# Layer 1 selective scan: per-band split of the decay floor between the scalar and vector engines, with the vector engine's band loop unrolled

A Trainium2 kernel in raw Bass, reviewed for correctness before it was run.

## The reference

~~~python
import numpy as np
import jax
import jax.numpy as jnp
def _softmax(x, axis=-1):
    return jax.nn.softmax(x, axis=axis)
def _gelu(x):
    return jax.nn.gelu(x, approximate=True)
def _silu(x):
    return jax.nn.silu(x)
def _sigmoid(x):
    return jax.nn.sigmoid(x)
def _layernorm(x, axis=-1, eps=1e-5):
    m = jnp.mean(x, axis=axis, keepdims=True)
    v = jnp.var(x, axis=axis, keepdims=True)
    return (x - m) / jnp.sqrt(v + eps)
def _scatter_add(tgt, idx, src, axis=0):
    return tgt.at[idx].add(src)
def _segment_sum(src, seg, n):
    return jax.ops.segment_sum(src, seg, n)
kernel_name = 'mk_conv_seq_d2_conv_nchw96_679cf8'
def setup_inputs(seed: int = 0):
    np.random.seed(seed)
    _w = jnp.asarray
    def _rec_inputs():
        import jax
        import jax.numpy as jnp
        _gk = jax.random.key(seed)
        x = 7.572e-06 + 1 * jax.random.normal(jax.random.fold_in(_gk, 1), (32, 96, 56, 56), jnp.float32)
        return x
    x = _rec_inputs()
    def _L0_conv_setup():
        import jax, jax.numpy as jnp
        import numpy as np
        LN_EPS = 1e-05
        key = jax.random.key(seed)
        ks = jax.random.split(key, 8)
        dim, B, H, W = (96, 32, 56, 56)
        return {'x': jax.random.normal(ks[0], (B, dim, H, W), jnp.float32), 'conv_w': jax.random.normal(ks[1], (dim, 1, 7, 7), jnp.float32) * 0.05, 'conv_b': jax.random.normal(ks[2], (dim,), jnp.float32) * 0.05, 'ln_g': jnp.ones((dim,), jnp.float32), 'ln_b': jnp.zeros((dim,), jnp.float32), 'w1': jax.random.normal(ks[3], (dim, 4 * dim), jnp.float32) * 0.05, 'b1': jax.random.normal(ks[4], (4 * dim,), jnp.float32) * 0.05, 'w2': jax.random.normal(ks[5], (4 * dim, dim), jnp.float32) * 0.05, 'b2': jax.random.normal(ks[6], (dim,), jnp.float32) * 0.05, 'layer_scale': jnp.ones((dim, 1, 1), jnp.float32)}
    _L0_conv_all = _L0_conv_setup()
    _L0_conv_in = {k: v for k, v in _L0_conv_all.items() if k in ('conv_w', 'conv_b', 'ln_g', 'ln_b', 'w1', 'b1', 'w2', 'b2', 'layer_scale', )}
    del _L0_conv_all
    def _L1_conv_setup():
        import jax, jax.numpy as jnp
        import numpy as np
        B_SZ, D, H, W = (32, 96, 64, 64)
        N = 4
        R = 6
        K = 5
        EPS = 1e-09
        LOG_EPS = float(np.log(EPS))
        def _forward(x, conv_w, conv_b, x_proj_w, dt_w, dt_b, A_logs, Ds):
            B, C, h, w = x.shape
            L = h * w
            x = jax.lax.conv_general_dilated(x, conv_w, window_strides=(1, 1), padding=((K // 2, K // 2), (K // 2, K // 2)), dimension_numbers=('NCHW', 'OIHW', 'NCHW'), feature_group_count=C)
            x = x + conv_b[None, :, None, None]
            x = jax.nn.silu(x)
            xs = x.reshape(B, C, L)
            x_dbl = jnp.einsum('kd,bdl->bkl', x_proj_w, xs)
            dts, Bs, Cs = (x_dbl[:, :R], x_dbl[:, R:R + N], x_dbl[:, R + N:])
            delta = jax.nn.softplus(jnp.einsum('dr,brl->bdl', dt_w, dts) + dt_b[None, :, None])
            A = -jnp.exp(A_logs)
            log_dA = jnp.maximum(delta[:, :, None, :] * A[None, :, :, None], LOG_EPS)
            P = jnp.exp(jnp.cumsum(log_dA, axis=-1))
            dB_u = delta[:, :, None, :] * Bs[:, None, :, :] * xs[:, :, None, :]
            hs = P * jnp.cumsum(dB_u / jnp.maximum(P, EPS), axis=-1)
            y = jnp.einsum('bdnl,bnl->bdl', hs, Cs) + xs * Ds[None, :, None]
            return y.reshape(B, C, h, w)
        key = jax.random.key(seed)
        ks = jax.random.split(key, 8)
        x = jax.random.normal(ks[0], (B_SZ, D, H, W), dtype=jnp.float32)
        conv_w = jax.random.normal(ks[1], (D, 1, K, K), dtype=jnp.float32) * (1.0 / K)
        conv_b = jax.random.normal(ks[2], (D,), dtype=jnp.float32) * 0.02
        x_proj_w = jax.random.normal(ks[3], (R + 2 * N, D), dtype=jnp.float32) * D ** (-0.5)
        dt_w = jax.random.uniform(ks[4], (D, R), dtype=jnp.float32, minval=-R ** (-0.5), maxval=R ** (-0.5))
        dt = jnp.exp(jax.random.uniform(ks[5], (D,), dtype=jnp.float32) * (np.log(0.1) - np.log(0.001)) + np.log(0.001))
        dt = jnp.clip(dt, 0.0001, None)
        dt_b = dt + jnp.log(-jnp.expm1(-dt))
        A_logs = jnp.log(jnp.broadcast_to(jnp.arange(1, N + 1, dtype=jnp.float32), (D, N)))
        Ds = jnp.ones((D,), dtype=jnp.float32)
        return {'x': x, 'conv_w': conv_w, 'conv_b': conv_b, 'x_proj_w': x_proj_w, 'dt_w': dt_w, 'dt_b': dt_b, 'A_logs': A_logs, 'Ds': Ds}
    _L1_conv_all = _L1_conv_setup()
    _L1_conv_in = {k: v for k, v in _L1_conv_all.items() if k in ('conv_w', 'conv_b', 'x_proj_w', 'dt_w', 'dt_b', 'A_logs', 'Ds', )}
    del _L1_conv_all
    return {
        "x": x,
        "L0_conv_conv_w": _L0_conv_in["conv_w"],
        "L0_conv_conv_b": _L0_conv_in["conv_b"],
        "L0_conv_ln_g": _L0_conv_in["ln_g"],
        "L0_conv_ln_b": _L0_conv_in["ln_b"],
        "L0_conv_w1": _L0_conv_in["w1"],
        "L0_conv_b1": _L0_conv_in["b1"],
        "L0_conv_w2": _L0_conv_in["w2"],
        "L0_conv_b2": _L0_conv_in["b2"],
        "L0_conv_layer_scale": _L0_conv_in["layer_scale"],
        "L1_conv_conv_w": _L1_conv_in["conv_w"],
        "L1_conv_conv_b": _L1_conv_in["conv_b"],
        "L1_conv_x_proj_w": _L1_conv_in["x_proj_w"],
        "L1_conv_dt_w": _L1_conv_in["dt_w"],
        "L1_conv_dt_b": _L1_conv_in["dt_b"],
        "L1_conv_A_logs": _L1_conv_in["A_logs"],
        "L1_conv_Ds": _L1_conv_in["Ds"],
    }
def reference(x, L0_conv_conv_w, L0_conv_conv_b, L0_conv_ln_g, L0_conv_ln_b, L0_conv_w1, L0_conv_b1, L0_conv_w2, L0_conv_b2, L0_conv_layer_scale, L1_conv_conv_w, L1_conv_conv_b, L1_conv_x_proj_w, L1_conv_dt_w, L1_conv_dt_b, L1_conv_A_logs, L1_conv_Ds):
    import jax
    import jax.numpy as jnp
    def _L0_conv_ref(x, conv_w, conv_b, ln_g, ln_b, w1, b1, w2, b2, layer_scale):
        import jax, jax.numpy as jnp
        import numpy as np
        LN_EPS = 1e-05
        dim = x.shape[1]
        h = jax.lax.conv_general_dilated(x, conv_w, window_strides=(1, 1), padding=((3, 3), (3, 3)), dimension_numbers=('NCHW', 'OIHW', 'NCHW'), feature_group_count=dim)
        h = h + conv_b[None, :, None, None]
        h = jnp.transpose(h, (0, 2, 3, 1))
        mu = jnp.mean(h, axis=-1, keepdims=True)
        var = jnp.var(h, axis=-1, keepdims=True)
        h = (h - mu) * jax.lax.rsqrt(var + LN_EPS) * ln_g + ln_b
        h = jax.nn.gelu(jnp.einsum('bhwc,cf->bhwf', h, w1) + b1, approximate=False)
        h = jnp.einsum('bhwf,fc->bhwc', h, w2) + b2
        h = jnp.transpose(h, (0, 3, 1, 2)) * layer_scale[None]
        return h + x
    def _L1_conv_ref(x, conv_w, conv_b, x_proj_w, dt_w, dt_b, A_logs, Ds):
        import jax, jax.numpy as jnp
        import numpy as np
        B_SZ, D, H, W = (32, 96, 64, 64)
        N = 4
        R = 6
        K = 5
        EPS = 1e-09
        LOG_EPS = float(np.log(EPS))
        def _forward(x, conv_w, conv_b, x_proj_w, dt_w, dt_b, A_logs, Ds):
            B, C, h, w = x.shape
            L = h * w
            x = jax.lax.conv_general_dilated(x, conv_w, window_strides=(1, 1), padding=((K // 2, K // 2), (K // 2, K // 2)), dimension_numbers=('NCHW', 'OIHW', 'NCHW'), feature_group_count=C)
            x = x + conv_b[None, :, None, None]
            x = jax.nn.silu(x)
            xs = x.reshape(B, C, L)
            x_dbl = jnp.einsum('kd,bdl->bkl', x_proj_w, xs)
            dts, Bs, Cs = (x_dbl[:, :R], x_dbl[:, R:R + N], x_dbl[:, R + N:])
            delta = jax.nn.softplus(jnp.einsum('dr,brl->bdl', dt_w, dts) + dt_b[None, :, None])
            A = -jnp.exp(A_logs)
            log_dA = jnp.maximum(delta[:, :, None, :] * A[None, :, :, None], LOG_EPS)
            P = jnp.exp(jnp.cumsum(log_dA, axis=-1))
            dB_u = delta[:, :, None, :] * Bs[:, None, :, :] * xs[:, :, None, :]
            hs = P * jnp.cumsum(dB_u / jnp.maximum(P, EPS), axis=-1)
            y = jnp.einsum('bdnl,bnl->bdl', hs, Cs) + xs * Ds[None, :, None]
            return y.reshape(B, C, h, w)
        return _forward(x, conv_w, conv_b, x_proj_w, dt_w, dt_b, A_logs, Ds)
    def _gn(v, G=32, eps=1e-5):
        B_, C_, H_, W_ = v.shape
        g = v.reshape(B_, G, C_ // G, H_, W_)
        m = jnp.mean(g, axis=(2, 3, 4), keepdims=True)
        s = jnp.var(g, axis=(2, 3, 4), keepdims=True)
        return ((g - m) / jnp.sqrt(s + eps)).reshape(v.shape)
    def _ln_c(v, eps=1e-6):
        m = jnp.mean(v, axis=1, keepdims=True)
        s = jnp.var(v, axis=1, keepdims=True)
        return (v - m) / jnp.sqrt(s + eps)
    def _ln_t(v, eps=1e-5):
        m = jnp.mean(v, axis=-1, keepdims=True)
        s = jnp.var(v, axis=-1, keepdims=True)
        return (v - m) / jnp.sqrt(s + eps)
    def _to_tokens(v):
        B_, C_, H_, W_ = v.shape
        return v.reshape(B_, C_, H_ * W_).transpose(0, 2, 1)
    def _from_tokens(t, like):
        B_, C_, H_, W_ = like.shape
        return t.transpose(0, 2, 1).reshape(B_, C_, H_, W_)
    x = _L0_conv_ref(x, L0_conv_conv_w, L0_conv_conv_b, L0_conv_ln_g, L0_conv_ln_b, L0_conv_w1, L0_conv_b1, L0_conv_w2, L0_conv_b2, L0_conv_layer_scale)
    x = _L1_conv_ref(x, L1_conv_conv_w, L1_conv_conv_b, L1_conv_x_proj_w, L1_conv_dt_w, L1_conv_dt_b, L1_conv_A_logs, L1_conv_Ds)
    return x
_drawn_inputs = setup_inputs
def setup_inputs(seed=0):
    import zlib
    import numpy as np
    out = dict(_drawn_inputs(seed))
    spreads = {'L0_conv_ln_g': (1.0, 0.2),
     'L0_conv_ln_b': (0.0, 0.3),
     'L0_conv_layer_scale': (1.0, 0.2),
     'L1_conv_Ds': (1.0, 0.2)}
    factors = {'L1_conv_conv_b': 2.892, 'L1_conv_dt_w': 4.693}
    for name, (base, spread) in spreads.items():
        noise = np.random.default_rng([zlib.crc32(name.encode()), seed]).standard_normal(out[name].shape)
        drawn = base * np.exp(spread * noise) if base else spread * noise
        out[name] = jnp.asarray(drawn.astype(out[name].dtype))
    for name, factor in factors.items():
        out[name] = (out[name] * factor).astype(out[name].dtype)
    return out
~~~

## The kernel before

This version passed the check below.

Parts that the change does not touch are left out, as marked.

~~~python
from contextlib import ExitStack
import numpy as np
import concourse.bass as bass
from concourse import mybir
F32 = mybir.dt.float32
F32R = mybir.dt.float32r
ALU = mybir.AluOpType
ACT = mybir.ActivationFunctionType
AX_X = mybir.AxisListType.X
ds = bass.ds
IMAGES, C, H, W = 32, 96, 56, 56
L = H * W
GI = 4
GROUPS = IMAGES // GI
ROWS = 2
TOK = ROWS * W
IMG_BLK = H // ROWS
BLOCKS = GI * IMG_BLK
BLKS = 4
BT = BLKS * TOK
BANDS = L // BT
UNITS = GI * BANDS
BANK = 512
CQ = 4
QUNITS = C // CQ
TW = 4
K1, PAD1 = 7, 3
COLS1 = W + 2 * PAD1
WIN1 = ROWS * COLS1
KT1 = (ROWS + K1 - 1) // ROWS
NWIN1 = (H + 2 * PAD1) // ROWS
TURNS1 = -(-NWIN1 // TW)
SLOTS1 = 6
FF = 4 * C
FT = FF // 128
FS = 2
LN_EPS = 1e-5
CHUNK = 7
CHUNKS = BLOCKS // CHUNK
K2, PAD2 = 5, 2
COLS2 = W + 2 * PAD2
WIN2 = ROWS * COLS2
KT2 = (ROWS + K2 - 1) // ROWS
NWIN2 = (H + 2 * PAD2) // ROWS
CB = 32
CBS = C // CB
TURNS2 = 2
TW2 = NWIN2 // TURNS2
SLOTS2 = 3
HALVES = 2
SLABS = 3
AHEAD = 5
ZSTEPS = 4
DA_SLOTS = 4
FLOOR_ACT = (1, 3)
N, R = 4, 6
EPS = 1e-9
TILES = GI * C // 128
STEPS = TILES * N
XB = 32
DT0 = 4 * GI
XD = N * XB
assert GI == N and DT0 + 2 * R <= XB
def window_copy(win, ps_stage, n):
    i, part = n // TURNS1, n % TURNS1
    a, z = part * TW, min((part + 1) * TW, NWIN1)
    return (win[:, :, i, a:z].rearrange("p c w -> p w c"),
            ps_stage[n % 2][0:WIN1, 0:(z - a) * C].rearrange("p (w c) -> p w c", c=C))
def layer0(nc, groups, x, t1, consts, x1):
    xrow = x.rearrange("b c h w -> (b c) (h w)")
    ximg = x.rearrange("b c h w -> (b c) h w")
    with ExitStack() as ctx:
        def sb(name, shape, dt=F32):
            return ctx.enter_context(nc.sbuf_tensor(name, shape, dt))
        def pb(name):
            return ctx.enter_context(nc.psum_tensor(name, [128, BANK], F32))
        def sem(name):
            return ctx.enter_context(nc.semaphore(name))
        ident = sb("ident1", [128, 128])
        w1 = sb("w1", [C, FF])
        w1_part = [sb(f"w1_{part}", [C, FF], F32R) for part in ("high", "low")]
        w2 = sb("w2", [128, FT, C])
        w2_part = [sb(f"w2_{part}", [128, FS, C], F32R) for part in ("high", "low")]
        b1 = sb("b1", [128, FT])
        b2 = sb("b2", [C, 1])
# ... lines 86 to 160 left out
        BORDERS = 4
        TURNS = GI * TURNS1
        TURN = {BANDS * (i - 1) + 3 + k: i * TURNS1 + 2 * k for i in range(1, GI) for k in range(TURNS1 // 2)}
        PREPARED = 5
        last = groups - 1
        @block.sync
        def _(sp):
# ... lines 168 to 183 left out
            def load_xres(f, u):
                sp.dma_start(xres[u % 2][:, :],
                             xrow[ds((f * GI + u // BANDS) * C, C), (u % BANDS) * BT:(u % BANDS + 1) * BT]
                             ).then_inc(xres_ready[u % 2], 16)
            sp.dma_start(*loads[0]).then_inc(ident_in, 16)
# ... lines 189 to 199 left out
            def group(g, more):
# ... lines 201 to 207 left out
                for u in range(UNITS):
                    if more and (u == 0 or u % BANDS == BANDS - 1) and (u + 1) // BANDS + 1 < GI:
                        i = (u + 1) // BANDS + 1
                        sp.wait_ge(win_turned, (g + 1) * TURNS + TURNS1 * i)
                        load_image(g + 1, i)
                    sp.wait_ge(x1_done, g * UNITS + u + 1)
                    sp.dma_start(x1[ds((g * GI + u // BANDS) * C, C), (u % BANDS) * BT:(u % BANDS + 1) * BT],
                                 x1o[u % 2][:, :]).then_inc(x1_stored[u % 2], 16)
                    if u + 2 < UNITS:
# ... lines 217 to 250 left out
        def _(dve):
# ... lines 252 to 254 left out
            def split_weights():
                dve.wait_ge(consts_in, 16 * 9)
                dve.wait_ge(shift_done, 1)
                nc.vector.tensor_tensor(b1[:, :], b1[:, :], ps_down[:, 0:FT], ALU.add).then_inc(prepared, 1)
                nc.vector.tensor_scalar(w1[:, :], w1[:, :], gain[:, 0:1], None, ALU.mult).then_inc(w1_scaled, 1)
                dve.wait_ge(w1_scaled, 1)
                nc.vector.tensor_copy(w1_part[0][:, :], w1[:, :]).then_inc(w1_high_ready, 1)
                dve.wait_ge(w1_high_ready, 1)
                nc.vector.tensor_tensor(w1_part[1][:, :], w1[:, :], w1_part[0][:, :], ALU.subtract).then_inc(prepared, 1)
                nc.vector.tensor_tensor(w2[:, :, :], w2[:, :, :],
                                        scale_row[:, :].unsqueeze(1).broadcast_to([128, FT, C]),
                                        ALU.mult).then_inc(w2_scaled, 1)
                nc.vector.tensor_tensor(b2[:, :], b2[:, :], scale_col[:, :], ALU.mult).then_inc(prepared, 1)
                dve.wait_ge(w2_scaled, 1)
                nc.vector.tensor_copy(w2_part[0][:, :, :], w2[:, 0:FS, :]).then_inc(w2_high_ready, 1)
# ... lines 270 to 279 left out
            def ln(g, c, step):
# ... lines 281 to 287 left out
                elif step == 1:
                    dve.wait_ge(ln_summed, n)
                    nc.vector.tensor_scalar(ln_mean[k][:, :], ln_sum[k][:, :], 1.0 / C, None,
                                            ALU.mult).then_inc(ln_mean_ready, 1)
                elif step == 2:
                    dve.wait_ge(ln_mean_ready, n)
# ... lines 294 to 302 left out
                else:
                    dve.wait_ge(rstd_ready, n)
                    nc.vector.tensor_tensor(blocks, blocks, ln_rstd[k][:, :].unsqueeze(2).broadcast_to(wide),
                                            ALU.mult).then_inc(ln_scaled, 1)
            def normed(g, u):
                dve.wait_ge(hn_high_ready, g * UNITS + u + 1)
# ... lines 309 to 424 left out
        def _(pe):
# ... lines 426 to 519 left out
            if last:
                with pe.Fori(0, last) as g:
                    group(g, True)
            group(last, False)
def layer1(nc, groups, x1, t2, consts, out):
    x1img = x1.rearrange("r (h w) -> r h w", h=H)
    with ExitStack() as ctx:
        def sb(name, shape, dt=F32):
            return ctx.enter_context(nc.sbuf_tensor(name, shape, dt))
        def pb(name):
            return ctx.enter_context(nc.psum_tensor(name, [128, BANK], F32))
        def sem(name):
            return ctx.enter_context(nc.semaphore(name))
# ... lines 533 to 540 left out
        conv_bias = sb("conv_bias", [128, TILES])
        a_neg = sb("a_neg", [128, TILES, N])
        minus_eps = sb("minus_eps", [128, 1])
        plus_eps = sb("plus_eps", [128, 1])
        zeros = sb("zeros", [128, STEPS])
        q_first = sb("q_first", [128, STEPS])
        xpad = sb("x1pad", [C, H + 2 * PAD2, COLS2])
        win = [sb(f"win2_{i}", [WIN2, CB, GI, NWIN2]) for i in range(2)]
# ... lines 549 to 556 left out
        delta = sb("delta", [128, TILES, BT])
        dxs = sb("dxs", [128, TILES, BT])
        d_a = [sb(f"d_a{i}", [128, BT]) for i in range(DA_SLOTS)]
        q = [sb(f"q{i}", [128, BT]) for i in range(2)]
        u = [sb(f"u{i}", [128, BT]) for i in range(2)]
        h = [sb(f"h{i}", [128, BT]) for i in range(2)]
        hc = [sb(f"hc{i}", [128, BT]) for i in range(2)]
        q_last = sb("q_last", [128, STEPS])
        h_last = sb("h_last", [128, STEPS])
        y = [sb(f"y{i}", [128, BT]) for i in range(2)]
        ps_front = [pb(f"ps_front{i}") for i in range(2)]
        ps_prep = [pb(f"ps_prep{i}") for i in range(2)]
        ps_b = [pb(f"ps_b{i}") for i in range(2)]
        ps_c = pb("ps_c")
        ps_y = pb("ps_y")
        consts_in = sem("consts2_in")
# ... lines 573 to 588 left out
        delta_ready = sem("delta_ready")
        dxs_ready = sem("dxs_ready")
        d_a_step = sem("d_a_step")
        d_a_ready = sem("d_a_ready")
        b_ready = sem("b_ready")
        c_ready = sem("c_ready")
        clamp_done = sem("clamp_done")
        q_done = sem("q_done")
        u_done = sem("u_done")
        gated = sem("gated")
        h_done = sem("h_done")
        hc_done = sem("hc_done")
        q_kept = sem("q_kept")
        h_kept = sem("h_kept")
        y_done = sem("y_done")
        y_kept = sem("y_kept")
# ... lines 605 to 607 left out
        CONSTS = 16 * 8
        BORDERS = 4
        PREPARED = 4 + TILES + 3
        S = BANDS * STEPS
        RUNS = BANDS * TILES
        FRONT = CBS * (GI * TURNS2 + CB // CQ)
        turns = [[("turn", cb, i, p) for i in range(GI) for p in range(TURNS2)] for cb in range(CBS)]
        units = list(turns[0])
        assert len(turns[0]) == CB // CQ
        for cb in range(CBS):
            for cu in range(CB // CQ):
                units.append(("conv", cb, cu, 0))
                if cb + 1 < CBS:
                    units.append(turns[cb + 1][cu])
        pieces = [(i, piece) for i in range(FRONT) for piece in range(1 if units[i][0] == "turn" else HALVES)]
        assert len(pieces) <= S - STEPS
        last_piece = {i: s for s, (i, _) in enumerate(pieces)}
        step_of = [s for s, (i, piece) in enumerate(pieces) if piece == 0]
        turn_unit = [units.index(("turn", k // GI, k % GI, TURNS2 - 1)) for k in range(CBS * GI)]
        conv_unit = [units.index(("conv", k // (CB // CQ), k % (CB // CQ), 0)) for k in range(QUNITS)]
        back_at = {0: range(0, 4), 1: range(4, 6), 8: range(6, 10), 9: range(10, 14), 10: range(14, 18), 11: range(18, 21)}
        silu_at = {1: (0, 6), 9: (6, 21)}
        back_banks = ps_prep + ps_front
        PROJECT_AT = (0, 1, 2)
        XD_AT = 3
        SPLIT_AT = 4
        DELTA_AT = (4, 5, 6)
        Z_AT = (5, 6, 7)
        SUM_AT = (7, 9, 11)
        def parts_slot(b):
            return 2 if b == 0 else b % 2
        def next_band(g, b):
            return (g, b + 1) if b + 1 < BANDS else (g + 1, 0)
        @block.sync
        def _(sp):
            sp.dma_start(ident[:, :], consts["ident"]).then_inc(ident_in, 16)
            small = [(xproj[:, :, :], consts["xproj"]),
                     (xs[:, 0, 0:2 * TILES * 128], consts["sel"]),
                     (xs[:, 1, 0:TILES * 128], consts["dtw"]),
                     (ds_col[:, :], consts["ds"]), (dt_bias[:, :], consts["dt_bias"]),
                     (conv_bias[:, :], consts["cb2"]), (low_rows[:, :], consts["low_rows"]),
                     (a_neg[:, :, :], consts["a_logs"])]
            def load_slab(f, first, k):
                if k >= SLABS:
                    sp.wait_ge(front_done, f * FRONT + turn_unit[k - SLABS] + 1)
                elif not first:
                    sp.wait_ge(front_done, (f - 1) * FRONT + turn_unit[k - SLABS] + 1)
                rows = slice(CB * (k % SLABS), CB * (k % SLABS) + CB)
                sp.dma_start(xpad[rows, PAD2:PAD2 + H, PAD2:PAD2 + W],
                             x1img[ds((f * GI + k % GI) * C + CB * (k // GI), CB), :, :]
                             ).then_inc(slab_ready[k % SLABS], 16)
            def load_taps(f, first, k):
                if k >= SLOTS2:
                    sp.wait_ge(front_done, f * FRONT + conv_unit[k - SLOTS2] + 1)
                elif not first:
                    sp.wait_ge(front_done, (f - 1) * FRONT + conv_unit[k - SLOTS2] + 1)
                sp.dma_start(taps[k % SLOTS2][:, :, :, :], t2[k]).then_inc(taps_ready[k % SLOTS2], 16)
            loads = [(load_slab, k, turn_unit[k] - TURNS2 + 1) for k in range(CBS * GI)]
            loads += [(load_taps, k, conv_unit[k]) for k in range(QUNITS)]
            loads.sort(key=lambda load: load[2])
            sp.wait_ge(xpad_zero, BORDERS)
            for n, (load, k, _) in enumerate(loads):
# ... lines 670 to 673 left out
            def store(g, r):
                b, t = r // TILES, r % TILES
                sp.wait_ge(y_kept, g * RUNS + r + 2)
                sp.dma_start(out[ds(g * GI * C + t * 128, 128), b * BT:(b + 1) * BT],
                             y[r % 2][:, :]).then_inc(y_stored[r % 2], 16)
# ... lines 679 to 681 left out
            def group(g, ahead):
                todo = loads[SLABS:] if ahead else []
                for s in range(S):
                    if ahead == 2 and s == S - 2 * STEPS:
                        first_slabs(g + 2)
                    while todo and step_of[todo[0][2]] <= s + AHEAD:
                        load, k, _ = todo.pop(0)
                        load(g + 1, False, k)
                    if s >= N + 2 and (s - N - 2) % N == 0:
                        store(g, (s - N - 2) // N)
                store(g, RUNS - 1)
            if last:
                first_slabs(1)
            if last > 1:
                with sp.Fori(0, last - 1) as g:
                    group(g, 2)
            if last:
                group(last - 1, 1)
            group(last, 0)
            for p in range(2):
                sp.wait_ge(y_stored[p], (groups * ((RUNS + 1 - p) // 2) + 1) * 16)
        @block.gpsimd
        def _(pool):
            nc.gpsimd.memset(zeros[:, :], 0.0).then_inc(prepared, 1)
            nc.gpsimd.memset(minus_eps[:, :], -EPS).then_inc(prepared, 1)
            nc.gpsimd.memset(plus_eps[:, :], EPS).then_inc(prepared, 1)
            nc.gpsimd.memset(q_first[:, :], float(np.float32(1) / np.float32(EPS))).then_inc(prepared, 1)
            pool.sem_inc(y_stored[0], 16)
            pool.sem_inc(y_stored[1], 16)
# ... lines 711 to 714 left out
            def split(f, b):
                pool.wait_ge(xd_ready, (f * BANDS + b + 1) * 2)
                nc.gpsimd.tensor_tensor(parts[parts_slot(b)][:, :], xd[:, :], high[:, :],
                                        ALU.subtract).then_inc(parts_ready, 1)
            def sum_delta(f, b, t, first=False):
                pool.wait_ge(z_step, (f * RUNS + b * TILES + t + 1) * ZSTEPS)
                if not first:
                    pool.wait_ge(d_a_ready, (f * BANDS + b - 1) * STEPS + (t + 1) * N)
                    pool.wait_ge(u_done, (f * BANDS + b - 1) * STEPS + (t + 1) * N)
                add(delta[:, t, :], z_pos[:, t, :], z_log[:, t, :]).then_inc(delta_ready, 1)
            def times_x(f, b, t):
                pool.wait_ge(delta_ready, f * RUNS + b * TILES + t + 1)
                nc.gpsimd.tensor_tensor(dxs[:, t, :], delta[:, t, :], xs[:, t, b * BT:(b + 1) * BT],
                                        ALU.mult).then_inc(dxs_ready, 1)
            def group(g, more):
                for s in range(S):
                    b, j = s // STEPS, s % STEPS
                    f, fb = next_band(g, b)
                    prepare = more or b + 1 < BANDS
                    pool.wait_ge(q_done, g * S + s + 1)
                    q_from = q[s % 2][:, BT - 1:BT] if b + 1 < BANDS else q_first[:, 0:1]
                    add(q_last[:, j:j + 1], q_from, zeros[:, 0:1]).then_inc(q_kept, 1)
                    if prepare and j == SPLIT_AT:
                        split(f, fb)
                    if prepare and j in SUM_AT:
                        sum_delta(f, fb, SUM_AT.index(j))
                    if prepare and j - 1 in SUM_AT:
                        times_x(f, fb, SUM_AT.index(j - 1))
                    pool.wait_ge(h_done, g * S + s + 1)
                    h_from = h[s % 2][:, BT - 1:BT] if b + 1 < BANDS else zeros[:, 0:1]
                    add(h_last[:, j:j + 1], h_from, zeros[:, 0:1]).then_inc(h_kept, 1)
                    if prepare and j == STEPS - 1:
                        times_x(f, fb, TILES - 1)
            add(q_last[:, :], q_first[:, :], zeros[:, :]).then_inc(q_kept, STEPS)
            add(h_last[:, :], zeros[:, :], zeros[:, :]).then_inc(h_kept, STEPS)
            split(0, 0)
            for t in range(TILES):
                sum_delta(0, 0, t, True)
                times_x(0, 0, t)
            if last:
                with pool.Fori(0, last) as g:
                    group(g, True)
            group(last, False)
        @block.vector
        def _(dve):
            for border in (xpad[:, 0:PAD2, :], xpad[:, PAD2 + H:, :],
                           xpad[:, PAD2:PAD2 + H, 0:PAD2], xpad[:, PAD2:PAD2 + H, PAD2 + W:]):
                nc.vector.memset(border, 0.0).then_inc(xpad_zero, 1)
            dve.wait_ge(consts_in, CONSTS)
            staged = xs[:, 1, 0:TILES * 128].rearrange("p (t q) -> p t q", t=TILES)
            nc.vector.tensor_copy(sel[:, :, :, :].rearrange("p k t q -> p (k t q)"),
                                  xs[:, 0, 0:2 * TILES * 128]).then_inc(prepared, 1)
            nc.vector.tensor_copy(dtw[0][:, :, :], staged).then_inc(dtw_high, 1)
            for t in range(TILES):
                nc.vector.tensor_scalar(skip[:, t, :], ident[:, :], ds_col[:, t:t + 1], None,
                                        ALU.mult).then_inc(prepared, 1)
            dve.wait_ge(dtw_high, 1)
            nc.vector.tensor_tensor(dtw[1][:, :, :], staged, dtw[0][:, :, :], ALU.subtract).then_inc(prepared, 1)
            dve.wait_ge(a_ready, 1)
            nc.vector.tensor_scalar(a_neg[:, :, :], a_neg[:, :, :], -1.0, None, ALU.mult).then_inc(prepared, 1)
            def clamp(n, j):
                dve.wait_ge(d_a_ready, n + j + 1)
                nc.vector.tensor_scalar(d_a[j % DA_SLOTS][:, :], d_a[j % DA_SLOTS][:, :], float(np.float32(EPS)), None,
                                        ALU.max).then_inc(clamp_done, 1)
            def times_b(n, runs, j):
                dve.wait_ge(b_ready, n + j + 1)
                if j % N == 0:
                    dve.wait_ge(dxs_ready, runs + j // N + 1)
                nc.vector.tensor_tensor(u[j % 2][:, :], dxs[:, j // N, :], ps_b[j % 2][:, 0:BT], ALU.mult).then_inc(u_done, 1)
            CLAMPED = [j for j in range(STEPS) if j % N not in FLOOR_ACT]
            def scan_q(n, clamps, kept, j):
                if j % N in FLOOR_ACT:
                    dve.wait_ge(d_a_ready, n + j + 1)
                else:
                    dve.wait_ge(clamp_done, clamps + CLAMPED.index(j) + 1)
                dve.wait_ge(q_kept, kept + j)
                nc.vector.tensor_tensor_scan(q[j % 2][:, :], d_a[j % DA_SLOTS][:, :], zeros[:, 0:1].broadcast_to([128, BT]), q_last[:, j:j + 1],
                                             ALU.mult, ALU.add).then_inc(q_done, 1)
            def gate(n, j):
                dve.wait_ge(q_done, n + j + 1)
                dve.wait_ge(u_done, n + j + 1)
                nc.vector.scalar_tensor_tensor(u[j % 2][:, :], q[j % 2][:, :], 1.0, u[j % 2][:, :],
                                               ALU.min, ALU.mult).then_inc(gated, 1)
            def scan_h(n, kept, j):
                dve.wait_ge(gated, n + j + 1)
                dve.wait_ge(h_kept, kept + j)
                nc.vector.tensor_tensor_scan(h[j % 2][:, :], d_a[j % DA_SLOTS][:, :], u[j % 2][:, :], h_last[:, j:j + 1],
                                             ALU.mult, ALU.add).then_inc(h_done, 1)
            def times_c(n, j):
                dve.wait_ge(h_done, n + j + 1)
                dve.wait_ge(c_ready, n + j + 1)
                nc.vector.tensor_tensor(hc[j % 2][:, :], h[j % 2][:, :], ps_c[:, 0:BT], ALU.mult).then_inc(hc_done, 1)
            with dve.Fori(0, groups) as g:
                with dve.Fori(0, BANDS) as b:
                    n = g * S + b * STEPS
                    runs = g * RUNS + b * TILES
                    kept = n + STEPS - 1
                    clamps = (g * BANDS + b) * len(CLAMPED)
                    clamp(n, 0)
                    times_b(n, runs, 0)
                    for j in range(STEPS):
                        scan_q(n, clamps, kept, j)
                        if j > 0:
                            times_c(n, j - 1)
                        gate(n, j)
                        if j + 1 in CLAMPED:
                            clamp(n, j + 1)
                        elif j + 1 < STEPS:
                            times_b(n, runs, j + 1)
                        scan_h(n, kept, j)
                        if j + 1 in CLAMPED:
                            times_b(n, runs, j + 1)
                    times_c(n, STEPS - 1)
        @block.scalar
        def _(act):
            def keep_front(f, i):
                kind, cb, k, p = units[i]
                act.wait_ge(front_done, f * FRONT + i + 1)
                if kind == "turn":
                    src = ps_front[i % 2][0:WIN2, 0:TW2 * CB].rearrange("p (w c) -> p w c", c=CB)
                    dst = win[cb % 2][:, :, k, p * TW2:(p + 1) * TW2].rearrange("p c w -> p w c")
                else:
                    c0 = cb * CB + k * CQ
                    src = ps_front[i % 2][0:TOK, 0:CQ * BLOCKS].rearrange("p (c i b) -> p c i b", c=CQ, i=GI)
                    dst = conv[:, :, :].rearrange("p b (i c) -> p c i b", i=GI)[:, c0:c0 + CQ, :, :]
                nc.scalar.activation(dst, src, ACT.Copy).then_inc(front_kept, 1)
            def silus(f, lo, hi):
                act.preload_act_table_set("silu_and_others")
                for r in range(lo, hi):
                    b, t = r // TILES, r % TILES
                    act.wait_ge(back_done, f * RUNS + r + 1)
                    nc.scalar.activation(xs[:, t, b * BT:(b + 1) * BT], back_banks[r % 4][:, 0:BT], ACT.Silu,
                                         bias=conv_bias[:, t:t + 1]).then_inc(xs_kept, 1)
                act.preload_act_table_set("natural_log_exp_and_others")
            def keep_xd(f, b, first=False):
                act.wait_ge(xd_done, f * BANDS + b + 1)
                if not first:
                    act.wait_ge(parts_ready, f * BANDS + b)
                nc.scalar.activation(xd[:, :], ps_prep[0][:, 0:BT], ACT.Copy).then_inc(xd_ready, 1)
                nc.scalar.activation(high[:, :], ps_prep[0][:, 0:BT], ACT.Identity,
                                     scale=low_rows[:, 0:1]).then_inc(xd_ready, 1)
            def softplus(f, b, t, late, first=False):
                n = (f * RUNS + b * TILES + t) * ZSTEPS
                bias = dt_bias[:, t:t + 1]
                if late:
                    act.wait_ge(z_step, n + 3)
                    nc.scalar.activation(z_log[:, t, :], z_log[:, t, :], ACT.Ln, bias=1.0).then_inc(z_step, 1)
                    return
                act.wait_ge(z_done, f * RUNS + b * TILES + t + 1)
                if not first:
                    act.wait_ge(delta_ready, f * RUNS + (b - 1) * TILES + t + 1)
                src = ps_prep[(1 + t) % 2][:, 0:BT]
                nc.scalar.activation(z_log[:, t, :], src, ACT.Abs, bias=bias).then_inc(z_step, 1)
                nc.scalar.activation(z_pos[:, t, :], src, ACT.Relu, bias=bias).then_inc(z_step, 1)
                act.wait_ge(z_step, n + 2)
                nc.scalar.activation(z_log[:, t, :], z_log[:, t, :], ACT.Exp, scale=-1.0).then_inc(z_step, 1)
            def exp_a(g, s, first=False):
                b, t, n = s % S // STEPS, s % STEPS // N, s % N
                if n == 0:
                    act.wait_ge(delta_ready, g * RUNS + s // N + 1)
                if not first:
                    act.wait_ge(h_done, g * S + s - DA_SLOTS + 1)
                nc.scalar.activation(d_a[s % DA_SLOTS][:, :], delta[:, t, :], ACT.Exp,
                                     scale=a_neg[:, t, n:n + 1]).then_inc(d_a_step if n in FLOOR_ACT else d_a_ready, 1)
            def floor_a(g, s, k):
                if s % N not in FLOOR_ACT:
                    return
                before = (g * (S // N) + s // N) * 2 * len(FLOOR_ACT) + FLOOR_ACT.index(s % N) * 2
                d = d_a[s % DA_SLOTS][:, :]
                act.wait_ge(d_a_step, before + 1 + k)
                if k == 0:
                    nc.scalar.activation(d, d, ACT.Relu, bias=minus_eps[:, 0:1]).then_inc(d_a_step, 1)
                else:
                    nc.scalar.activation(d, d, ACT.Identity, bias=plus_eps[:, 0:1]).then_inc(d_a_ready, 1)
            def keep_y(g, r):
                act.wait_ge(y_done, g * RUNS + r + 1)
                act.wait_ge(y_stored[r % 2], (g * ((RUNS + 1 - r % 2) // 2) + r // 2 + 1) * 16)
                nc.scalar.activation(y[r % 2][:, :], ps_y[:, 0:BT], ACT.Copy).then_inc(y_kept, 1)
            def group(g, more):
                for s in range(S):
                    b, j = s // STEPS, s % STEPS
                    f, fb = next_band(g, b)
                    ahead = s + DA_SLOTS - 1
                    if more or ahead < S:
                        exp_a(g, ahead)
                    if more and s - 1 in last_piece.values():
                        keep_front(g + 1, pieces[s - 1][0])
                    if more or ahead < S:
                        floor_a(g, ahead, 0)
                    if s >= N + 1 and (s - N - 1) % N == 0:
                        keep_y(g, (s - N - 1) // N)
                    if more or ahead < S:
                        floor_a(g, ahead, 1)
                    if more or b + 1 < BANDS:
                        if j == XD_AT + (b + 1 == BANDS):
                            keep_xd(f, fb)
                        if j - 1 in Z_AT:
                            softplus(f, fb, Z_AT.index(j - 1), True)
                        if j in Z_AT:
                            softplus(f, fb, Z_AT.index(j), False)
                    if more and b + 1 == BANDS and j in silu_at:
                        silus(f, *silu_at[j])
                keep_y(g, RUNS - 1)
            act.preload_act_table_set("natural_log_exp_and_others")
            act.wait_ge(consts_in, CONSTS)
            nc.scalar.activation(a_neg[:, :, :], a_neg[:, :, :], ACT.Exp).then_inc(a_ready, 1)
            for i in range(FRONT):
                keep_front(0, i)
            act.wait_ge(prepared, PREPARED)
            silus(0, 0, RUNS)
            keep_xd(0, 0, True)
            for t in range(TILES):
                softplus(0, 0, t, False, True)
                softplus(0, 0, t, True, True)
            for s in range(DA_SLOTS - 1):
                exp_a(0, s, True)
                floor_a(0, s, 0)
                floor_a(0, s, 1)
            if last:
                with act.Fori(0, last) as g:
                    group(g, True)
            group(last, False)
        @block.tensor
        def _(pe):
            def front_waits(f, i, first=False):
                kind, cb, k, p = units[i]
                if i < 2 and not first:
                    pe.wait_ge(xs_kept, f * RUNS)
                if kind == "turn":
                    slab = cb * GI + k
                    pe.wait_ge(slab_ready[slab % SLABS], (f * (CBS * GI // SLABS) + slab // SLABS + 1) * 16)
                    if i >= 2:
                        pe.wait_ge(front_kept, f * FRONT + i - 1)
                else:
                    n = cb * (CB // CQ) + k
                    pe.wait_ge(taps_ready[n % SLOTS2], (f * (QUNITS // SLOTS2) + n // SLOTS2 + 1) * 16)
                    pe.wait_ge(front_kept, f * FRONT + (i if k == 0 else i - 1))
            def front(i, piece):
                kind, cb, k, p = units[i]
                if kind == "turn":
# ... lines 955 to 957 left out
                    for w in range(TW2):
                        mm = nc.tensor.transpose(ps_front[i % 2][0:WIN2, w * CB:(w + 1) * CB],
                                                 pixels[:, (p * TW2 + w) * WIN2:(p * TW2 + w + 1) * WIN2],
                                                 ident[rows, rows])
                else:
                    n = cb * (CB // CQ) + k
                    for c in range(piece * CQ // HALVES, (piece + 1) * CQ // HALVES):
# ... lines 965 to 972 left out
            def back(f, r, first=False):
                b, t = r // TILES, r % TILES
                if r == 0:
                    pe.wait_ge(front_kept, (f + 1) * FRONT)
                if r == 0 and not first:
                    pe.wait_ge(z_step, (f * RUNS - 1) * ZSTEPS + 2)
                if r in (8, 9) and not first:
                    pe.wait_ge(z_step, (f * RUNS + r - 7) * ZSTEPS + 2)
                if r >= 4:
                    pe.wait_ge(xs_kept, f * RUNS + r - 3)
                for j in range(BLKS):
                    mm = nc.tensor.transpose(back_banks[r % 4][:, j * TOK:(j + 1) * TOK],
                                             conv[:, b * BLKS + j, t * 128:(t + 1) * 128], ident[0:TOK, 0:TOK])
                mm.then_inc(back_done, 1)
            def project(f, b, t, first=False):
                if t == 0 and b < 2:
                    pe.wait_ge(xs_kept, f * RUNS + (RUNS if b or first else silu_at[1][1]))
                if t == 0 and b > 0:
                    pe.wait_ge(z_step, (f * RUNS + (b - 1) * TILES + 1) * ZSTEPS + 2)
                mm = nc.tensor.matmul(ps_prep[0][:, 0:BT], xproj[:, t, :], xs[:, t, b * BT:(b + 1) * BT],
                                      start=(t == 0), stop=(t == TILES - 1))
                if t == TILES - 1:
                    mm.then_inc(xd_done, 1)
            def delta_rows(f, b, t):
                if t == 0:
                    pe.wait_ge(parts_ready, f * BANDS + b + 1)
                else:
                    pe.wait_ge(z_step, (f * RUNS + b * TILES + t - 1) * ZSTEPS + 2)
                bank = ps_prep[(1 + t) % 2]
                for part in range(2):
# ... lines 1003 to 1005 left out
            def spread(bank, which, s):
                b, t, n = s // STEPS, s % STEPS // N, s % N
                rows = slice(n * XB, (n + 1) * XB)
                return nc.tensor.matmul(bank[:, 0:BT], sel[rows, which, t, :], parts[parts_slot(b)][rows, :],
                                        start=True, stop=True)
            def spread_b(g, s, first=False):
                if s % STEPS == 0:
                    pe.wait_ge(parts_ready, g * BANDS + s // STEPS + 1)
                if not first:
                    pe.wait_ge(u_done, g * S + s - 1)
                spread(ps_b[s % 2], 0, s % S).then_inc(b_ready, 1)
            def spread_c(g, s, first=False):
                if not first:
                    pe.wait_ge(hc_done, g * S + s)
                spread(ps_c, 1, s).then_inc(c_ready, 1)
            def add_y(g, s):
                b, t, n = s // STEPS, s % STEPS // N, s % N
                r = b * TILES + t
                if n == 0:
                    pe.wait_ge(y_kept, g * RUNS + r + 1)
                    nc.tensor.matmul(ps_y[:, 0:BT], skip[:, t, :], xs[:, t, b * BT:(b + 1) * BT],
                                     start=True, stop=False)
                pe.wait_ge(hc_done, g * S + s + 1)
                mm = nc.tensor.matmul(ps_y[:, 0:BT], ident[:, :], hc[s % 2][:, :],
                                      start=False, stop=(n == N - 1))
                if n == N - 1:
                    mm.then_inc(y_done, 1)
            def group(g, more):
                for s in range(S):
                    b, j = s // STEPS, s % STEPS
                    f, fb = next_band(g, b)
                    if more and s < len(pieces) and pieces[s][1] == 0:
                        front_waits(g + 1, pieces[s][0])
                    spread_c(g, s)
                    if more or s + 2 < S:
                        spread_b(g, s + 2)
                    if more and s < len(pieces):
                        front(*pieces[s])
                    if s > 0:
# ... lines 1045 to 1084 left out
def lay_out(i):
    def rows(a):
        a = np.tile(a, (GI,) + (1,) * (a.ndim - 1))
# ... lines 1088 to 1118 left out
def program(nc, groups, a, out):
    x1 = nc.dram_tensor("x1_dram", (IMAGES * C, L), F32, kind="Internal").ap()
    layer0(nc, groups, a["x"], a["t1"], a, x1)
    layer1(nc, groups, x1, a["t2"], a, out)
def kernel(**inputs):
# ... lines 1124 to 1127 left out
    a = {name: nc.dram_tensor(f"in_{name}_dram", v.shape, mybir.dt.from_np(v.dtype), kind="ExternalInput").ap()
         for name, v in arrays.items()}
    out = nc.dram_tensor("out_dram", (IMAGES * C, L), F32, kind="ExternalOutput").ap()
# ... lines 1131 to 1134 left out
~~~

## The change

The decay factors exp(delta·A) must be floored at EPS before the scans. The change moves more of that work from the vector engine to the scalar engine: eight of twelve steps are floored there in bands 0 to 5, and six in the last band, where the scalar engine also runs the next group's SiLUs. Because the pattern now differs by band, the vector engine's inner hardware loop over bands becomes one Python-unrolled sequence of S steps per group. This also lets the next band's first clamp and multiply overlap the end of the current band.

~~~diff
--- before.py
+++ after.py
@@ -51,9 +51,10 @@
 SLABS = 3
 AHEAD = 5
 ZSTEPS = 4
 DA_SLOTS = 4
-FLOOR_ACT = (1, 3)
+FLOOR_STEPS = (1, 2, 3, 4, 5, 7, 9, 11)
+FLOOR_LAST = (1, 3, 5, 7, 9, 11)
 N, R = 4, 6
 EPS = 1e-9
 TILES = GI * C // 128
 STEPS = TILES * N
@@ -635,8 +636,10 @@
         Z_AT = (5, 6, 7)
         SUM_AT = (7, 9, 11)
         def parts_slot(b):
             return 2 if b == 0 else b % 2
+        floored = [s for s in range(S) if s % STEPS in (FLOOR_STEPS if s < S - STEPS else FLOOR_LAST)]
+        clamped = [s for s in range(S) if s not in floored]
         def next_band(g, b):
             return (g, b + 1) if b + 1 < BANDS else (g + 1, 0)
         @block.sync
         def _(sp):
@@ -771,61 +774,60 @@
             dve.wait_ge(dtw_high, 1)
             nc.vector.tensor_tensor(dtw[1][:, :, :], staged, dtw[0][:, :, :], ALU.subtract).then_inc(prepared, 1)
             dve.wait_ge(a_ready, 1)
             nc.vector.tensor_scalar(a_neg[:, :, :], a_neg[:, :, :], -1.0, None, ALU.mult).then_inc(prepared, 1)
-            def clamp(n, j):
-                dve.wait_ge(d_a_ready, n + j + 1)
-                nc.vector.tensor_scalar(d_a[j % DA_SLOTS][:, :], d_a[j % DA_SLOTS][:, :], float(np.float32(EPS)), None,
+            def clamp(g, s):
+                dve.wait_ge(d_a_ready, g * S + s + 1)
+                nc.vector.tensor_scalar(d_a[s % DA_SLOTS][:, :], d_a[s % DA_SLOTS][:, :], float(np.float32(EPS)), None,
                                         ALU.max).then_inc(clamp_done, 1)
-            def times_b(n, runs, j):
-                dve.wait_ge(b_ready, n + j + 1)
-                if j % N == 0:
-                    dve.wait_ge(dxs_ready, runs + j // N + 1)
-                nc.vector.tensor_tensor(u[j % 2][:, :], dxs[:, j // N, :], ps_b[j % 2][:, 0:BT], ALU.mult).then_inc(u_done, 1)
-            CLAMPED = [j for j in range(STEPS) if j % N not in FLOOR_ACT]
-            def scan_q(n, clamps, kept, j):
-                if j % N in FLOOR_ACT:
-                    dve.wait_ge(d_a_ready, n + j + 1)
+            def times_b(g, s):
+                dve.wait_ge(b_ready, g * S + s + 1)
+                if s % N == 0:
+                    dve.wait_ge(dxs_ready, g * RUNS + s // N + 1)
+                nc.vector.tensor_tensor(u[s % 2][:, :], dxs[:, s % STEPS // N, :], ps_b[s % 2][:, 0:BT],
+                                        ALU.mult).then_inc(u_done, 1)
+            def scan_q(g, s):
+                j = s % STEPS
+                if s in floored:
+                    dve.wait_ge(d_a_ready, g * S + s + 1)
                 else:
-                    dve.wait_ge(clamp_done, clamps + CLAMPED.index(j) + 1)
-                dve.wait_ge(q_kept, kept + j)
-                nc.vector.tensor_tensor_scan(q[j % 2][:, :], d_a[j % DA_SLOTS][:, :], zeros[:, 0:1].broadcast_to([128, BT]), q_last[:, j:j + 1],
+                    dve.wait_ge(clamp_done, g * len(clamped) + clamped.index(s) + 1)
+                dve.wait_ge(q_kept, g * S + s + STEPS - 1)
+                nc.vector.tensor_tensor_scan(q[s % 2][:, :], d_a[s % DA_SLOTS][:, :],
+                                             zeros[:, 0:1].broadcast_to([128, BT]), q_last[:, j:j + 1],
                                              ALU.mult, ALU.add).then_inc(q_done, 1)
-            def gate(n, j):
-                dve.wait_ge(q_done, n + j + 1)
-                dve.wait_ge(u_done, n + j + 1)
-                nc.vector.scalar_tensor_tensor(u[j % 2][:, :], q[j % 2][:, :], 1.0, u[j % 2][:, :],
+            def gate(g, s):
+                dve.wait_ge(q_done, g * S + s + 1)
+                dve.wait_ge(u_done, g * S + s + 1)
+                nc.vector.scalar_tensor_tensor(u[s % 2][:, :], q[s % 2][:, :], 1.0, u[s % 2][:, :],
                                                ALU.min, ALU.mult).then_inc(gated, 1)
-            def scan_h(n, kept, j):
-                dve.wait_ge(gated, n + j + 1)
-                dve.wait_ge(h_kept, kept + j)
-                nc.vector.tensor_tensor_scan(h[j % 2][:, :], d_a[j % DA_SLOTS][:, :], u[j % 2][:, :], h_last[:, j:j + 1],
+            def scan_h(g, s):
+                j = s % STEPS
+                dve.wait_ge(gated, g * S + s + 1)
+                dve.wait_ge(h_kept, g * S + s + STEPS - 1)
+                nc.vector.tensor_tensor_scan(h[s % 2][:, :], d_a[s % DA_SLOTS][:, :], u[s % 2][:, :], h_last[:, j:j + 1],
                                              ALU.mult, ALU.add).then_inc(h_done, 1)
-            def times_c(n, j):
-                dve.wait_ge(h_done, n + j + 1)
-                dve.wait_ge(c_ready, n + j + 1)
-                nc.vector.tensor_tensor(hc[j % 2][:, :], h[j % 2][:, :], ps_c[:, 0:BT], ALU.mult).then_inc(hc_done, 1)
+            def times_c(g, s):
+                dve.wait_ge(h_done, g * S + s + 1)
+                dve.wait_ge(c_ready, g * S + s + 1)
+                nc.vector.tensor_tensor(hc[s % 2][:, :], h[s % 2][:, :], ps_c[:, 0:BT], ALU.mult).then_inc(hc_done, 1)
             with dve.Fori(0, groups) as g:
-                with dve.Fori(0, BANDS) as b:
-                    n = g * S + b * STEPS
-                    runs = g * RUNS + b * TILES
-                    kept = n + STEPS - 1
-                    clamps = (g * BANDS + b) * len(CLAMPED)
-                    clamp(n, 0)
-                    times_b(n, runs, 0)
-                    for j in range(STEPS):
-                        scan_q(n, clamps, kept, j)
-                        if j > 0:
-                            times_c(n, j - 1)
-                        gate(n, j)
-                        if j + 1 in CLAMPED:
-                            clamp(n, j + 1)
-                        elif j + 1 < STEPS:
-                            times_b(n, runs, j + 1)
-                        scan_h(n, kept, j)
-                        if j + 1 in CLAMPED:
-                            times_b(n, runs, j + 1)
-                    times_c(n, STEPS - 1)
+                if 0 in clamped:
+                    clamp(g, 0)
+                times_b(g, 0)
+                for s in range(S):
+                    scan_q(g, s)
+                    if s > 0:
+                        times_c(g, s - 1)
+                    gate(g, s)
+                    if s + 1 in clamped:
+                        clamp(g, s + 1)
+                    elif s + 1 < S:
+                        times_b(g, s + 1)
+                    scan_h(g, s)
+                    if s + 1 in clamped:
+                        times_b(g, s + 1)
+                times_c(g, S - 1)
         @block.scalar
         def _(act):
             def keep_front(f, i):
                 kind, cb, k, p = units[i]
@@ -874,13 +876,13 @@
                     act.wait_ge(delta_ready, g * RUNS + s // N + 1)
                 if not first:
                     act.wait_ge(h_done, g * S + s - DA_SLOTS + 1)
                 nc.scalar.activation(d_a[s % DA_SLOTS][:, :], delta[:, t, :], ACT.Exp,
-                                     scale=a_neg[:, t, n:n + 1]).then_inc(d_a_step if n in FLOOR_ACT else d_a_ready, 1)
+                                     scale=a_neg[:, t, n:n + 1]).then_inc(d_a_step if s % S in floored else d_a_ready, 1)
             def floor_a(g, s, k):
-                if s % N not in FLOOR_ACT:
+                if s % S not in floored:
                     return
-                before = (g * (S // N) + s // N) * 2 * len(FLOOR_ACT) + FLOOR_ACT.index(s % N) * 2
+                before = ((g + s // S) * len(floored) + floored.index(s % S)) * 2
                 d = d_a[s % DA_SLOTS][:, :]
                 act.wait_ge(d_a_step, before + 1 + k)
                 if k == 0:
                     nc.scalar.activation(d, d, ACT.Relu, bias=minus_eps[:, 0:1]).then_inc(d_a_step, 1)
~~~

## The check

The check is the build for the chip, then a run in the instruction-level simulator with its race detector on. The run must end, and the outputs must be finite and agree with the reference within bounds. The ways it can end:

A. it passes
B. a data race: two accesses to the same memory (SBUF, PSUM or DRAM) that nothing orders, a PSUM bank conflict among them
C. a semaphore race: a wait that different increments can meet, or an increment or clear that is not ordered with a wait and can change what the wait sees
D. deadlock or hang: instructions wait on each other for ever, whether the build finds the cycle, the simulator stops, or the run times out
E. NaN or inf turns up in an output or on the way
F. wrong values: finite, but they differ from the reference by more than the check allows
G. a read of memory that was never written or still holds another tile's data, or an access out of bounds
H. the build refuses the kernel: no space, an operand or instruction that the hardware rules do not allow, or a check of the builder such as low-precision accumulation
I. the chip stops the program with an error

## The review, before the run

Sizes: BANDS = 7, STEPS = 12, S = 84, RUNS = 21, groups = 8. `floored` holds 6·8 + 6 = 54 steps and `clamped` holds 30. Since 84 is divisible by 4 and 2, `s % DA_SLOTS` and `s % 2` keep their phase across groups.

**d_a_step.** A floored step increments it twice, once from the Exp and once from the Relu, so a group adds 108. `before = ((g + s // S) * len(floored) + floored.index(s % S)) * 2` matches. In the preamble, step 1 waits for 1 and 2, and step 2 waits for 3 and 4. Lookahead steps 84, 85 and 86 map to steps 0, 1 and 2 of the next group. Step 86 gives ((g+1)·54 + 1)·2, as it should.

**d_a_ready.** There is one increment per step, from the Exp if clamped and from the Identity if floored. The scalar engine finishes both floor parts before the next `exp_a`, so increments land in step order. `g * S + s + 1` is right in `scan_q` and `clamp`. The Pool's `sum_delta` wait also stays valid, because the Identity comes after the Exp that read `delta`.

**clamp_done.** Every clamped step is clamped once: step 0 by `if 0 in clamped`, the others by `if s + 1 in clamped`. The wait is `g * len(clamped) + clamped.index(s) + 1`. `times_b` also runs once per step, and at s = 83 neither branch fires.

**d_a slots.** `exp_a(s)` waits for `h_done` ≥ g·S + s − 3, so `scan_h(s-4)` has finished with the slot. The in-place Relu and Identity are separated by `d_a_step` waits.

**Band boundary (least trusted place).** The vector order is now `gate(11)`, `clamp(12)`, `scan_h(11)`, `times_b(12)`, `scan_q(12)`, `times_c(11)`.
- `clamp(12)` needs scalar iteration 9, which needs `h_done` ≥ 9 and the next band's first `delta_ready`, made in Pool iteration 7. Its `keep_y` needs step 7's product. Nothing there waits on `scan_h(11)`.
- `times_b(12)` needs PE's `spread_b(12)` in PE iteration 10 and `dxs_ready` from Pool iteration 8.
- `scan_q(12)` needs `q_kept` ≥ 23, which is 12 initial plus keeps 0 to 10. Pool iteration 10 supplies it.
- `times_c(11)` needs `spread_c(11)`, which needs `hc_done` ≥ 11 from loop 11. No cycle forms.

**Moved multiplies.** For the newly floored steps 2 and 4, `times_b(s+1)` now precedes `scan_h(s)`. It needs PE iteration s−1. That iteration can wait on the scalar engine's `keep_front` of iteration s−1, which needs only `scan_h(s-2)`.

**Scalar iteration 1 of a band.** `keep_y` now sits between the floor halves of step 4. It needs products through step s−2, available in vector loop s−1; `scan_q(s+3)` comes later.

**u, q, h, hc.** `times_b(s+1)` overwrites the `u` last read by `scan_h(s-1)`, and `times_c(s-1)` has already waited for that. `q_kept` and `h_kept` at g·S + s + 11 cover the Pool's read from step s−2. `hc[s % 2]` is protected by `c_ready`, because PE runs `add_y(s-2)` before `spread_c(s)`.

**parts and PSUM.** The Pool's `split` at step 4 waits for `q_done` of that step. This still follows `times_c` of the previous band's last step, so the reused `parts` slot is free. `ps_b` and `ps_c` keep their `u_done` and `hc_done` guards.

**Last band.** `FLOOR_LAST` equals the former pattern, and the SiLU interplay and group boundary keep their order.

**Numerics.** Relu(d − EPS) + EPS was already used for n = 1 and 3. For n = 0 and 2 it differs from max by rounding only.

**Build.** No new tensors or semaphores are added, shapes are unchanged, and no shown line still names `FLOOR_ACT`. The `g * S + s` wait form is already used on PE and ACT. The longer vector program resembles the existing unrolled streams.

Chances: A 93%, B 1.5%, C 1%, D 2%, E 0.3%, F 1%, G 0.2%, H 0.8%, I 0.2%.

Forecast: A

## The result

The version passed the check.

## Why

With the values in the code, BANDS is 7, STEPS 12, S 84 and RUNS 21. `floored` has 6·8 + 6 = 54 entries and `clamped` has 30.

**Counting a pattern that differs by band.** The floor split no longer repeats every band, so both counters now count by group. The scalar engine adds two to `d_a_step` per floored step, 108 per group. `before = ((g + s // S) * len(floored) + floored.index(s % S)) * 2` gives exactly that base. The scalar engine runs three steps ahead, so in iterations 81 to 83 it issues steps 84 to 86. `s // S` adds one group there and `s % S` selects steps 0 to 2.

If `s % S` were missing only in the Exp line, step 85 would raise `d_a_ready` instead of `d_a_step`. `floor_a` would then wait for 109 while the count stood at 108, and the scalar engine would stop (not run).

On the vector side, `clamp_done` rises 30 times per group, matching `g * len(clamped) + clamped.index(s) + 1`. A rule of four clamps in each of seven bands would give a base of 28. From the second group its waits could be met by an earlier step's clamp (not run).

**The seam between bands.** The old inner loop ended with `times_c(n, STEPS - 1)` before the next band's first clamp. The new order is `gate(11)`, `clamp(12)`, `scan_h(11)`, `times_b(12)`, `scan_q(12)`, `times_c(11)`. Thus `clamp(12)` stands before `scan_h(11)` in code order and must not depend on it.

It does not. Its Exp is issued in scalar iteration 9 and waits for `h_done` at `g * S + s - DA_SLOTS + 1`, which is 9 in the first group. `scan_h(8)` supplies that. The `delta` it reads comes from Pool iteration 7. With a single `d_a` slot the same wait would ask for 12, which only `scan_h(11)`, standing after `clamp(12)`, could supply. The two would then wait for each other, and by the same count `clamp(6)` and `scan_h(5)` would already have stopped the kernel (not run).

**Carried state.** `scan_q(12)` waits for `q_kept` at `g * S + s + STEPS - 1`, which is 23: 12 from the start and one for each of steps 0 to 10. This covers `q_last` column 0. It also covers the Pool's read of `q[0]` after step 10, before `scan_q(12)` overwrites that buffer. `h_kept` does the same for `scan_h`.

**Slots.** S divides by 4 and by 2, so `s % DA_SLOTS` and `s % 2` keep their phase across groups. The `h_done` wait in `exp_a` means `scan_h` of step s−4 has released the `d_a` slot. The in-place Relu and Identity each wait on `d_a_step`.

**Parts reuse.** `times_c(11)` now comes after `scan_q(12)`, but the Pool's `split` runs at step 4 of the band, after `q_done` of that step. By then `times_c(11)` has waited for `c_ready`, so the earlier band's last `spread_c` has finished reading the slot.

**Values.** Steps 2 and 4 gain the Relu(d − EPS) + EPS form already used on odd steps. Both forms floor at float32 EPS.

The pass confirms the end result with the race detector on. It does not show which waits were tight, how large the error margin is, or whether the new split is faster. No run with a wait removed is shown.

## On a chip

The pass leaves speed open: the vector loop body grows from 66 to 450 compute instructions, and the Trainium skill's "Advanced Engine Details and Errata" page gives an instruction cache of only two lines of 256 instructions, so fetch stalls at the loop's back edge are possible (not run). The skill's "ScalarE: Activation LUTs" page says Exp comes from a fitted table and measures up to 165 ULP of error on trn2 for inputs in [1,2), which is not the range of the non-positive arguments delta·A of the decay factors here. No chip run is shown, so the error margin there is open.

## The review in hindsight

The forecast was right. The step that decided it was the band boundary, which the review named as the least trusted place and then worked through with numbers. It wrote out the new vector order and placed `clamp(12)` before `scan_h(11)`. It then traced each wait back to its producer: "`clamp(12)` needs scalar iteration 9, which needs `h_done` ≥ 9". That closes the most natural deadlock suspicion by the wait in `exp_a`.

The second useful step was counting both semaphores over a whole group instead of a band, 108 for `d_a_step` and 30 for `clamp_done`. It then tried the lookahead steps 84 to 86 in the formula. Those are the only trips where `s // S` and `s % S` matter, so a check of the ordinary steps alone would have proved less.

It also followed the moved `times_b` calls for steps 2 and 4 through the tensor engine to `keep_front`, where a cycle could have hidden. No real flaw decided anything.

## What to carry to other kernels

When a repeating pattern becomes irregular, recount every semaphore over the smallest period that still repeats, and try the formula on the lookahead trips that cross into the next period. When a hardware loop is unrolled, write out the new order at the old loop boundary and trace each early wait back to its producer, to see that it does not need an instruction standing later on the same engine. Check too whether the period is a multiple of every rotating buffer count; where it is not, as RUNS = 21 is not for the two `y` buffers here, check that the guards still cover each slot across the period's end, as the separate `y_stored` counts do here.
